# A change to a kernel

A Trainium2 kernel in raw Bass. Each change is traced through the code before it is run; then its result is given, and at the end why.

## The inputs

From the reference program:

~~~python
kernel_name = 'mk_perceiver_d1_seqx_r4_2cc050'
~~~

The reference program's inputs, by name, type and shape:

~~~text
x: float32 [128, 32, 256]
ctx_1024: float32 [128, 257, 256]
L0_xattn_w_sim: float32 [768]
L0_xattn_b_sim: float32 [1]
L0_xattn_W_qv: float32 [1024, 256]
L0_xattn_b_qv: float32 [256]
L0_attn_A: float32 [256, 16, 16]
L0_attn_Bp: float32 [256, 16]
L0_attn_Cp: float32 [256, 16]
L0_attn_Dp: float32 [256]
L0_attn_Wg: float32 [256, 256]
L0_attn_bg: float32 [256]
L0_attn_gamma: float32 [256]
L0_attn_beta: float32 [256]
L0_ffn_fast_b: float32 [16, 16]
L0_ffn_w_fc: float32 [1024, 256]
L0_ffn_w_proj: float32 [256, 1024]
L0_ffn_u: float32 [1024, 16]
L0_ffn_v: float32 [16, 256]
L0_ffn_gate: float32 []
~~~

## The kernel

This version passes the check below. Parts that the changes do not touch are left out, as marked.

~~~python
from contextlib import ExitStack
import numpy as np
import concourse.bass as bass
from concourse import mybir
F32 = mybir.dt.float32
F32R = mybir.dt.float32r
ALU = mybir.AluOpType
ACT = mybir.ActivationFunctionType
AX = mybir.AxisListType
P = 128
EPS = 1e-5
def at_least(eng, sem, count):
    if isinstance(count, int) and count <= 0:
        return
    eng.wait_ge(sem, count)
def known(eng, count):
    return count if isinstance(count, int) else eng.snap(eng.to_reg(count))
def own_waits(eng, ident_made):
    eng.wait_ge(ident_made, 2)
def perceiver_layer(nc, x, ctx, w_sim, b_sim, W_qv, b_qv, A, Bp, Cp, Dp, Wg, bg, gamma, beta,
                    fast_b, w_fc, w_proj, u, v, gate, out):
    BATCH, L, D = x.shape
    J = ctx.shape[1]
    JT = (J - 1) // P
    KD = D // P
    NB = P // L
    GROUPS = BATCH // NB
    N = A.shape[1]
    HID = w_fc.shape[0]
    MT = HID // P
    RANK = u.shape[1]
    CQ = D // NB
    CH = 4
    TOK = CH * P
    CHUNKS = GROUPS // CH
    LAG = L - 1
# ... lines 37 to 39 left out
    gated_dram = nc.dram_tensor("gated_tokens", [BATCH * L, D], F32, kind="Internal").ap()
    scan_dram = nc.dram_tensor("scan_tokens", [BATCH * L, D], F32, kind="Internal").ap()
    SHIFTS = 8
    impulse_dram = nc.dram_tensor("impulse", [D, SHIFTS, 2 * L], F32, kind="Internal").ap()
    def row(vector):
        return vector.rearrange("(a n) -> a n", a=1)
    def everywhere(vector):
        return bass.AP(tensor=vector.tensor, offset=vector.offset, ap=[[0, P]] + [list(d) for d in vector.ap])
    with ExitStack() as whole:
        def sb(name, shape, dt=F32, scope=whole):
            return scope.enter_context(nc.sbuf_tensor(name, shape, dt))
        def ps(name, scope, shape=(P, 512)):
            return scope.enter_context(nc.psum_tensor(name, list(shape), F32))
        def sem(name):
            return whole.enter_context(nc.semaphore(name))
        resid = sb("resid", [P, GROUPS, D])
        scan_x = sb("scan_x", [P, BATCH, CQ])
        toeplitz = sb("toeplitz", [P, CQ, P])
# ... lines 58 to 98 left out
        def magnitudes(dve, scale, w, loaded):
            dve.wait_ge(loaded, 16)
            dve.tensor_reduce(scale, w, AX.X, ALU.add, apply_absolute_value=True).then_inc(sums_done, 1)
        def scales(dve, scale, width, columns, nth):
            dve.wait_ge(sums_done, nth)
            dve.tensor_scalar(scale, scale, 1.0 / width, 1e-5, ALU.mult, ALU.max).then_inc(scales_done, 1)
            dve.wait_ge(scales_done, nth)
            for i, half in enumerate((0.5, -0.5)):
                ins = dve.tensor_scalar(thresholds[:, i, columns], scale, half, None, ALU.mult)
            ins.then_inc(thresholds_done, 1)
        def ternary(dve, i, nth):
            w = fc_in[:, i, :] if i < MT else proj_in[:, i - MT, :]
            b = below[:, 0:D] if i < MT else below[:, :]
            dve.wait_ge(thresholds_done, nth)
            at_least(dve, ternary_done, i)
            dve.tensor_scalar(b, w, thresholds[:, 1, i:i + 1], None, ALU.is_lt).then_inc(below_done, 1)
            dve.wait_ge(below_done, i + 1)
            dve.scalar_tensor_tensor(out=w, in0=w, scalar=thresholds[:, 0, i:i + 1], in1=b,
                                     op0=ALU.is_gt, op1=ALU.subtract).then_inc(ternary_done, 1)
        def scan_load(sp, first_group, groups):
            for q in range(NB):
                rows = gated_dram[bass.ds(first_group * P, groups * P), :]
                src = bass.AP(tensor=rows.tensor, offset=rows.offset + q * CQ,
                              ap=[[D, L], [L * D, groups * NB], [1, CQ]])
                sp.dma_start(scan_x[q * L:(q + 1) * L, bass.ds(first_group * NB, groups * NB), :],
                             src).then_inc(scan_loaded, 16)
        with ExitStack() as one:
# ... lines 126 to 128 left out
            SQUARES = KD * N * N
# ... lines 130 to 148 left out
            bsim_all = sb("bsim_all", [P, 1], scope=s1)
            own_batch = sb("own_batch", [P, NB], scope=s1)
            hc = [sb(f"hc{p}", [P, D], scope=s1) for p in range(2)]
            hc_probT = [sb(f"hc_probT{p}", [P, 2, 2, P], scope=s1) for p in range(2)]
            hcwT = sb("hcwT", [P, KD, P], scope=s1)
            prob = [sb(f"prob{p}", [P, J], scope=s1) for p in range(2)]
            pick = sb("pick", [P, NB], scope=s1)
            hbT = sb("hbT", [P, KD, P], scope=s1)
            hcqT = sb("hcqT", [P, KD, P], scope=s1)
            hc_hi, hc_lo, hcq_hi, hcq_lo = (sb(n, [P, KD, P], F32R, scope=s1) for n in ("hc_hi", "hc_lo", "hcq_hi", "hcq_lo"))
            hb_hi, hb_lo, hq_hi, hq_lo = (sb(n, [P, KD, P], F32R, scope=s1) for n in ("hb_hi", "hb_lo", "hq_hi", "hq_lo"))
            z = sb("z", [P, D], scope=s1)
            zT = sb("zT", [P, KD, P], scope=s1)
            gate_in, dots = (y_in[:, i, :] for i in range(2))
            hq = xn[:, 0, :]
            gated = [sb(f"gated{p}", [P, D], scope=s1) for p in range(2)]
            bn1 = sb("bn1", [P, 6], scope=s1)
            mv1 = sb("mv1", [P, 2], scope=s1)
            ve1 = sb("ve1", [P, 1], scope=s1)
            rstd1 = sb("rstd1", [P, 1], scope=s1)
            bn2 = sb("bn2", [P, 6], scope=s1)
            mv2 = sb("mv2", [P, 2], scope=s1)
            ve2 = sb("ve2", [P, 1], scope=s1)
            rstd2 = sb("rstd2", [P, 1], scope=s1)
            nmr2 = sb("nmr2", [P, 1], scope=s1)
            s1_dot = [sb(f"s1_dot{p}", [P, 1], scope=s1) for p in range(2)]
            neg_max = sb("neg_max", [P, 1], scope=s1)
            row_sum = sb("row_sum", [P, 1], scope=s1)
            row_rec = sb("row_rec", [P, 1], scope=s1)
            best = sb("best", [P, 1], scope=s1)
            bestT = sb("bestT", [P, L], scope=s1)
            neg_top = sb("neg_top", [P, 1], scope=s1)
            top_e = sb("top_e", [P, 1], scope=s1)
            top_eT = sb("top_eT", [P, L], scope=s1)
            top_sum = sb("top_sum", [P, 1], scope=s1)
            top_rec = sb("top_rec", [P, 1], scope=s1)
            c_sb = sb("c_sb", [P, KD, N], scope=s1)
            d_sb = sb("d_sb", [P, KD], scope=s1)
            impulse = sb("impulse_sb", [P, KD, 2 * L], scope=s1)
            turn_ps = [ps(f"turn_ps{i}", s1) for i in range(2)]
            score_ps = ps("score_ps", s1)
            side_ps = ps("side_ps", s1)
            att_ps = ps("att_ps", s1)
            feat_ps = ps("feat_ps", s1)
            qv_ps = ps("qv_ps", s1)
            gate_ps = ps("gate_ps", s1)
            w1_ps = att_ps[:, 256:256 + D]
            gate_th = gate_ps[:, 256:256 + D]
            consts_loaded = sem("consts_loaded")
            w1_loaded = sem("w1_loaded")
            late_loaded = sem("late_loaded")
            states_in = sem("states_in")
            x_loaded = [sem(f"x_loaded{p}") for p in range(2)]
            ctx_loaded = [sem(f"ctx_loaded{p}") for p in range(2)]
            end_loaded = [sem(f"end_loaded{p}") for p in range(2)]
            masks_made = sem("masks_made")
            zeroed = sem("zeroed")
            wg_turned = sem("wg_turned")
            wgT_ready = sem("wgT_ready")
            ends_turned = sem("ends_turned")
            endsT_ready = sem("endsT_ready")
            bn1_done, mv1_done, ve1_done, rstd1_done = (sem(n) for n in ("bn1_done", "mv1_done", "ve1_done", "rstd1_done"))
            bn2_done, mv2_done, ve2_done, rstd2_done = (sem(n) for n in ("bn2_done", "mv2_done", "ve2_done", "rstd2_done"))
            hc_ready = sem("hc_ready")
            dot_done = sem("dot_done")
            w1_placed = sem("w1_placed")
            nmr2_done = sem("nmr2_done")
            bqv_added = sem("bqv_added")
            side_turned = sem("side_turned")
            side_copied = sem("side_copied")
            hcwT_ready = sem("hcwT_ready")
            ctx_turned = sem("ctx_turned")
            ctxT_copied = sem("ctxT_copied")
            end_placed = sem("end_placed")
            scored = sem("scored")
            neg_max_ready = sem("neg_max_ready")
            best_ready = sem("best_ready")
            bestT_ready = sem("bestT_ready")
            neg_top_ready = sem("neg_top_ready")
            exp_done = sem("exp_done")
            row_rec_ready = sem("row_rec_ready")
            prob_ready = sem("prob_ready")
            top_done = sem("top_done")
            top_rec_ready = sem("top_rec_ready")
            pick_ready = sem("pick_ready")
            pooled = sem("pooled")
            attended = sem("attended")
            hq_ready = sem("hq_ready")
            hb_ready = sem("hb_ready")
            hq_turned = sem("hq_turned")
            hcqT_ready = sem("hcqT_ready")
            hc_hi_ready, hc_lo_ready = sem("hc_hi_ready"), sem("hc_lo_ready")
            hb_hi_ready, hb_lo_ready = sem("hb_hi_ready"), sem("hb_lo_ready")
            hq_hi_ready, hq_lo_ready = sem("hq_hi_ready"), sem("hq_lo_ready")
            hcq_hi_ready, hcq_lo_ready = sem("hcq_hi_ready"), sem("hcq_lo_ready")
            wqv_hi_ready, wqv_lo_ready = sem("wqv_hi_ready"), sem("wqv_lo_ready")
            projected = sem("projected")
            x1_ready = sem("x1_ready")
            z_ready = sem("z_ready")
            beta_added = sem("beta_added")
            z_turned = sem("z_turned")
            zT_ready = sem("zT_ready")
            gate_summed = sem("gate_summed")
            gate_in_ready = sem("gate_in_ready")
            tanh_done = sem("tanh_done")
            gated_ready = sem("gated_ready")
            v_next_ready = sem("v_next_ready")
            state_kept = sem("state_kept")
            imp_dot = sem("imp_dot")
            imp_sum = sem("imp_sum")
            imp_first = sem("imp_first")
            impulse_ready = sem("impulse_ready")
            impulse_stored = sem("impulse_stored")
            CONSTS = 2
            LATE = 7
            STATE_LOADS = 3
            STATE_COUNTS = {1: (0,), 2: (1, 2), 3: (3, 4)}
            assert GROUPS - 2 + 1 == L - 1
            FIRST = 4
            def software_pipeline(eng, step):
                for i in range(FIRST):
                    step(i, 0, STATE_COUNTS.get(i, ()))
                with eng.Fori(FIRST // 2, GROUPS // 2 - 1) as pair:
                    for k in range(2):
                        step(pair * 2, k, (pair * 2 + k + 1,))
                for i in range(GROUPS - 2, GROUPS + 2):
                    step(i, 0, ())
            def stages(base, k):
                g = base + k
                if isinstance(g, int):
                    return g, g % 2, g < GROUPS, 1 <= g <= GROUPS, g >= 2
                return g, k, True, True, True
            def min_groups(g):
                return min(g, GROUPS) if isinstance(g, int) else g
            def sixteen(base, k, back):
                if isinstance(base, int):
                    return 16 * ((base + k - back) // 2 + 1)
                return base * 8 + 16 * ((k - back) // 2 + 1)
            block = one.enter_context(nc.Block())
            @block.sync
            def _(sp):
                def load_x(g, p):
                    sp.dma_start(resid[:, bass.ds(g, 1), :].rearrange("p a d -> p (a d)"),
                                 x_tok[bass.ds(g * P, P), :]).then_inc(x_loaded[p], 16)
                def load_ctx(g, p):
                    sp.dma_start(ctxn[p][:, :, :, :],
                                 ctx[bass.ds(g * NB, NB), 0:J - 1, :].rearrange("b (q t) d -> q b t d", t=JT)
                                 ).then_inc(ctx_loaded[p], 16)
                def load_end(g, p):
                    rows = ctx[bass.ds(g * NB, NB), J - 1, :]
                    src = bass.AP(tensor=rows.tensor, offset=rows.offset, ap=[[J * D, NB], [0, L], [1, D]])
                    sp.dma_start(ctx_end[p][:, :], src).then_inc(end_loaded[p], 16)
                load_x(0, 0)
                sp.dma_start(w1_all[:, :], everywhere(w_sim[0:D])).then_inc(w1_loaded, 16)
                sp.dma_start(bsim_all[:, :], everywhere(b_sim)).then_inc(w1_loaded, 16)
                load_ctx(0, 0)
                sp.dma_start(ends[:, :], ctx[:, J - 1, :]).then_inc(consts_loaded, 16)
                sp.dma_start(w23[:, :, :], bass.AP(tensor=w_sim.tensor, offset=D, ap=[[1, P], [D, 2], [P, KD]]),
                             allow_slow_non_contiguous=True).then_inc(consts_loaded, 16)
                load_end(0, 0)
                load_x(1, 1)
                load_ctx(1, 1)
                load_end(1, 1)
                sp.dma_start(wqv_raw, W_qv.rearrange("(k p) n -> p k n", p=P)).then_inc(late_loaded, 16)
                sp.dma_start(wg_in[:, :, :], Wg.rearrange("(k p) n -> p k n", p=P)).then_inc(late_loaded, 16)
                sp.dma_start(bqv_all[:, :], everywhere(b_qv)).then_inc(late_loaded, 16)
                sp.dma_start(bg_all[:, :], everywhere(bg)).then_inc(late_loaded, 16)
                sp.dma_start(beta_all[:, :], everywhere(beta)).then_inc(late_loaded, 16)
                sp.dma_start(gamma_all[:, :], everywhere(gamma)).then_inc(late_loaded, 16)
                sp.dma_start(d_sb[:, :], Dp.rearrange("(k p) -> p k", p=P),
                             allow_slow_non_contiguous=True).then_inc(late_loaded, 16)
                sp.dma_start(a_sb[:, :, :], A.rearrange("(k p) n m -> p k (n m)", p=P)).then_inc(states_in, 16)
                sp.dma_start(states[:, :, 0, :], Bp.rearrange("(k p) n -> p k n", p=P)).then_inc(states_in, 16)
                sp.dma_start(c_sb[:, :, :], Cp.rearrange("(k p) n -> p k n", p=P)).then_inc(states_in, 16)
                def step(base, k, _):
                    g, p, has_a, has_b, has_c = stages(base, k)
                    inside = not isinstance(g, int)
                    if inside or g + 2 < GROUPS:
                        at_least(sp, hc_ready, g + 1)
                        load_x(g + 2, p)
                        at_least(sp, attended, g + 1)
                        load_ctx(g + 2, p)
                        at_least(sp, hq_ready, g + 1)
                        load_end(g + 2, p)
                    if has_c:
                        at_least(sp, gated_ready, g - 1)
                        sp.dma_start(gated_dram[bass.ds((g - 2) * P, P), :], gated[p][:, :]
                                     ).then_inc(gated_stored[p], 16)
                for i in range(2):
                    step(i, 0, ())
                def scan_load_pair(base):
                    sp.wait_ge(gated_stored[0], base * 8 - 16)
                    sp.wait_ge(gated_stored[1], base * 8 - 16)
                    scan_load(sp, base - 4, 2)
                def body(base):
                    step(base, 0, ())
                    if not isinstance(base, int) or base >= 4:
                        scan_load_pair(base)
                    step(base, 1, ())
                body(2)
                with sp.Fori(FIRST // 2, GROUPS // 2 - 1) as pair:
                    body(pair * 2)
                def toeplitz_load(q):
                    for first in range(0, L, SHIFTS):
                        src = bass.AP(tensor=impulse_dram.tensor, offset=q * CQ * SHIFTS * 2 * L + LAG - first,
                                      ap=[[2 * L - 1, SHIFTS], [SHIFTS * 2 * L, CQ], [1, L]])
                        sp.dma_start(toeplitz[q * L + first:q * L + first + SHIFTS, :, q * L:(q + 1) * L], src
                                     ).then_inc(toeplitz_loaded, 16)
                step(GROUPS - 2, 0, ())
                scan_load_pair(GROUPS - 2)
                sp.wait_ge(impulse_ready, 1)
                for c in range(KD):
                    sp.dma_start(impulse_dram[c * P:(c + 1) * P, :, :],
                                 impulse[:, c, :].unsqueeze(1).broadcast_to([P, SHIFTS, 2 * L])).then_inc(impulse_stored, 16)
                sp.dma_start(fc_in[:, :, :], w_fc.rearrange("(m p) d -> p m d", p=P)).then_inc(fc_loaded, 16)
                sp.dma_start(proj_in[:, :, :], w_proj.rearrange("(k p) h -> p k h", p=P)).then_inc(proj_loaded, 16)
                sp.wait_ge(impulse_stored, 16 * KD)
                sp.wait_ge(zeroed, FIRST)
                toeplitz_load(0)
                toeplitz_load(1)
                step(GROUPS - 1, 0, ())
                scan_load_pair(GROUPS)
                toeplitz_load(2)
                toeplitz_load(3)
                step(GROUPS, 0, ())
                sp.wait_ge(scan_loaded, 16 * NB * (GROUPS // 2 - 1))
                sp.wait_ge(gated_stored[0], 16 * (GROUPS // 2))
                scan_load(sp, GROUPS - 2, 1)
                step(GROUPS + 1, 0, ())
            @block.tensor
            def _(pe):
                pe.wait_ge(ident_made, 2)
                def turn_context(g, p, b):
                    at_least(pe, ctxT_copied, g * 4 + b - 1)
                    for c in range(KD):
                        for t in range(JT):
                            mm = pe.transpose(turn_ps[b % 2][:, (c * JT + t) * P:(c * JT + t + 1) * P],
                                              ctxn[p][:, b, t, c * P:(c + 1) * P], ident[:, :])
                    mm.then_inc(ctx_turned, 1)
                def project(parts, row, first=False, last=False):
                    hi, lo = parts
                    for part, w in ((hi, wqv_hi), (hi, wqv_lo), (lo, wqv_hi)):
                        for c in range(KD):
                            mm = pe.matmul(qv_ps[:, 0:D], part[:, c, :], w[:, row * KD + c, :],
                                           start=(first and part is hi and w is wqv_hi and c == 0),
                                           stop=(last and part is lo and c == KD - 1))
                    return mm
                def step(base, k, _):
                    g, p, has_a, has_b, has_c = stages(base, k)
                    o = 1 - p
                    if has_a or has_b:
                        at_least(pe, side_copied, g)
                        if has_a:
                            at_least(pe, hc_ready, g + 1)
                            for c in range(KD):
                                mm = pe.transpose(side_ps[:, c * P:(c + 1) * P], hc[p][:, c * P:(c + 1) * P], ident[:, :])
                        if has_b:
                            at_least(pe, prob_ready, g)
                            for t in range(JT):
                                mm = pe.transpose(side_ps[:, 256 + t * P:256 + (t + 1) * P],
                                                  prob[o][:, t * P:(t + 1) * P], ident[:, :])
                        mm.then_inc(side_turned, 1)
                    if has_a:
                        at_least(pe, ctx_loaded[p], sixteen(base, k, 0))
                        turn_context(g, p, 0)
                        turn_context(g, p, 1)
                        if isinstance(g, int) and g == 0:
                            pe.wait_ge(consts_loaded, 16 * CONSTS)
                            for c in range(KD):
                                mm = pe.transpose(feat_ps[:, c * P:(c + 1) * P], ends[:, c * P:(c + 1) * P], ident[:, :])
                            mm.then_inc(ends_turned, 1)
                    if has_b:
                        if isinstance(g, int) and g == 1:
                            pe.wait_ge(endsT_ready, 1)
                        at_least(pe, pick_ready, g)
                        at_least(pe, hq_hi_ready, g - 1)
                        at_least(pe, hq_lo_ready, g - 1)
                        for c in range(KD):
                            mm = pe.matmul(feat_ps[:, 256 + c * NB:256 + (c + 1) * NB], hc[o][:, c * P:(c + 1) * P],
                                           pick[:, :], start=True, stop=True)
                        mm.then_inc(pooled, 1)
                        at_least(pe, side_copied, g + 1)
                        at_least(pe, hq_ready, g - 1)
                        at_least(pe, dot_done, min_groups(g + 1))
                        for t in range(JT):
                            for b in range(NB):
                                mm = pe.matmul(att_ps[b * L:(b + 1) * L, 0:D], hc_probT[p][:, 1, t, b * L:(b + 1) * L],
                                               ctxn[o][:, b, t, :], start=(t == 0), stop=(t == JT - 1))
                        mm.then_inc(attended, 1)
                    if has_a:
                        turn_context(g, p, 2)
                        turn_context(g, p, 3)
                    if has_c:
                        if isinstance(g, int) and g == 2:
                            pe.wait_ge(wgT_ready, 1)
                        at_least(pe, z_ready, g - 1)
                        for c in range(KD):
                            mm = pe.transpose(gate_ps[:, 256 + c * P:256 + (c + 1) * P], z[:, c * P:(c + 1) * P],
                                              ident[:, :])
                        mm.then_inc(z_turned, 1)
                    if has_b:
                        at_least(pe, hb_ready, g)
                        at_least(pe, hq_ready, g)
                        for c in range(KD):
                            mm = pe.transpose(feat_ps[:, c * P:(c + 1) * P], hq[:, c * P:(c + 1) * P], ident[:, :])
                        mm.then_inc(hq_turned, 1)
                        if isinstance(g, int) and g == 1:
                            pe.wait_ge(late_loaded, 16 * LATE)
                            for e in range(KD):
                                for c in range(KD):
                                    mm = pe.transpose(gate_ps[:, (c * KD + e) * P:(c * KD + e + 1) * P],
                                                      wg_in[:, e, c * P:(c + 1) * P], ident[:, :])
                            mm.then_inc(wg_turned, 1)
                            pe.wait_ge(wqv_lo_ready, 1)
                        at_least(pe, hc_hi_ready, g)
                        at_least(pe, hc_lo_ready, g)
                        at_least(pe, x1_ready, g - 1)
                        project((hc_hi, hc_lo), 0, first=True)
                    if has_a:
                        at_least(pe, ctxT_copied, g * 4 + 4)
                        at_least(pe, end_placed, g + 1)
                        at_least(pe, hcwT_ready, g + 1)
# ... lines 471 to 482 left out
                    if has_b:
# ... lines 484 to 491 left out
                        project((hcq_hi, hcq_lo), 2, last=True).then_inc(projected, 1)
                software_pipeline(pe, step)
            @block.scalar
            def _(act):
                act.wait_ge(w1_loaded, 16 * 2)
                act.copy(w1_ps, w1_all[:, :]).then_inc(w1_placed, 1)
                def step(base, k, _):
                    g, p, has_a, has_b, has_c = stages(base, k)
                    o = 1 - p
                    def turned_context(b):
                        at_least(act, ctx_turned, g * 4 + b + 1)
                        act.copy(ctxT[:, b, :, 0:J - 1], turn_ps[b % 2][:, :].rearrange("p (k j) -> p k j", k=KD)
                                 ).then_inc(ctxT_copied, 1)
# ... lines 505 to 509 left out
                    if has_a or has_b:
# ... lines 511 to 514 left out
                        at_least(act, attended, g - 2)
                        first, last = (0 if has_a else 1), (2 if has_b else 1)
                        act.copy(hc_probT[p][:, first:last, :, :],
                                 side_ps[:, first * 256:last * 256].rearrange("p (f k t) -> p f k t", f=last - first, k=2)
# ... lines 519 to 578 left out
                    if isinstance(g, int) and g == 0:
                        act.wait_ge(late_loaded, 16 * LATE)
                        act.copy(wqv_hi, wqv_raw).then_inc(wqv_hi_ready, 1)
                software_pipeline(act, step)
            @block.gpsimd
            def _(pool):
# ... lines 585 to 587 left out
                pool.wait_ge(ident_made, 1)
                pool.affine_select(out=ident[:, :], in_=ident[:, :], compare_op=ALU.not_equal, fill=1.0, base=0,
                                   pattern=[[-1, P]], channel_multiplier=1).then_inc(ident_made, 1)
                pool.wait_ge(masks_made, 1)
# ... lines 592 to 596 left out
                def inverse_deviation(dst, src, ready, made, count):
                    at_least(pool, ready, count)
                    pool.tensor_tensor(dst, src, neg_half[:, 0:1], ALU.pow).then_inc(made, 1)
                def state_product(count):
                    at_least(pool, state_kept, count)
                    state = states[:, :, bass.ds(count, 1), :].rearrange("p k a n -> p k (a n)")
                    pool.tensor_tensor(v_next[:, :, :, :],
                                       a_sb[:, :, :].rearrange("p k (n m) -> p k m n", n=N),
                                       state.unsqueeze(2).broadcast_to([P, KD, N, N]),
                                       ALU.mult).then_inc(v_next_ready, 1)
                def low_part(lo, full, hi, hi_ready, lo_ready, count):
                    at_least(pool, hi_ready, count)
                    at_least(pool, projected, count - 1)
                    pool.tensor_tensor(lo, full, hi.bitcast(F32), ALU.subtract).then_inc(lo_ready, 1)
                def add_bqv(g):
                    at_least(pool, hc_ready, g + 1)
                    r = resid[:, bass.ds(g, 1), :].rearrange("p a d -> p (a d)")
                    pool.tensor_tensor(r, r, bqv_all[:, :], ALU.add).then_inc(bqv_added, 1)
                def step(base, k, state_steps):
                    g, p, has_a, has_b, has_c = stages(base, k)
                    inside = not isinstance(g, int)
                    o = 1 - p
                    if has_a:
                        if not inside and g == 0:
                            pool.wait_ge(endsT_ready, 1)
                        at_least(pool, scored, g)
                        pool.tensor_copy(ctxT[:, :, :, J - 1],
                                         endsT[:, :, bass.ds(g * NB, NB)].rearrange("p k b -> p b k")
                                         ).then_inc(end_placed, 1)
                    if has_b:
                        low_part(hc_lo[:, :, :], hc_probT[o][:, 0, :, :], hc_hi[:, :, :], hc_hi_ready, hc_lo_ready, g)
                    if has_c:
                        at_least(pool, z_ready, g - 2)
                        inverse_deviation(rstd2[:, :], ve2[:, :], ve2_done, rstd2_done, g - 1)
                    if inside or g + 1 < GROUPS:
                        at_least(pool, hc_ready, g + 1)
                        inverse_deviation(rstd1[:, :], ve1[:, :], ve1_done, rstd1_done, g + 2)
                    if has_c:
                        at_least(pool, z_ready, g - 1)
                        r = resid[:, bass.ds(g - 2, 1), :].rearrange("p a d -> p (a d)")
                        pool.tensor_tensor(r, r, beta_all[:, :], ALU.add).then_inc(beta_added, 1)
                    if not inside and g == 1:
                        pool.wait_ge(states_in, 16 * STATE_LOADS)
                    for s in state_steps[:1]:
                        state_product(s)
                    if not inside and g == GROUPS - 2:
                        pool.wait_ge(state_kept, L - 1)
                        w = states[:, :, 0:L, :]
                        pool.tensor_tensor(w, w, c_sb[:, :, :].unsqueeze(2).broadcast_to([P, KD, L, N]), ALU.mult
                                           ).then_inc(imp_dot, 1)
                    if not inside and g == 0:
                        pool.wait_ge(late_loaded, 16 * LATE)
                        add_bqv(0)
                    if inside or g + 1 < GROUPS:
                        add_bqv(g + 1)
                    if has_b:
                        low_part(hb_lo[:, :, :], hbT[:, :, :], hb_hi[:, :, :], hb_hi_ready, hb_lo_ready, g)
                        low_part(hcq_lo[:, :, :], hcqT[:, :, :], hcq_hi[:, :, :], hcq_hi_ready, hcq_lo_ready, g)
                    for s in state_steps[1:]:
                        state_product(s)
                    if not inside and g < FIRST:
                        part = CQ // FIRST
                        pool.memset(toeplitz[:, g * part:(g + 1) * part, :], 0.0).then_inc(zeroed, 1)
                inverse_deviation(rstd1[:, :], ve1[:, :], ve1_done, rstd1_done, 1)
                pool.memset(impulse[:, :, :], 0.0)
                software_pipeline(pool, step)
            @block.vector
            def _(dve):
# ... lines 665 to 690 left out
                def state_sum(count):
                    at_least(dve, v_next_ready, count + 1)
                    dve.tensor_reduce(states[:, :, bass.ds(count + 1, 1), :].rearrange("p k a n -> p k (a n)"),
                                      v_next[:, :, :, :], AX.X, ALU.add).then_inc(state_kept, 1)
                def impulse_response():
                    dve.wait_ge(imp_dot, 1)
                    dve.wait_ge(zeroed, FIRST)
                    dve.tensor_reduce(impulse[:, :, LAG:LAG + L], states[:, :, 0:L, :], AX.X, ALU.add).then_inc(imp_sum, 1)
                    dve.wait_ge(imp_sum, 1)
                    dve.scalar_tensor_tensor(out=impulse[:, :, LAG], in0=d_sb[:, :], scalar=1.0, in1=impulse[:, :, LAG],
                                             op0=ALU.add, op1=ALU.add).then_inc(imp_first, 1)
                    dve.wait_ge(imp_first, 1)
                    dve.tensor_scalar(impulse[:, :, LAG:LAG + L], impulse[:, :, LAG:LAG + L], 0.5, None, ALU.mult).then_inc(impulse_ready, 1)
                def step(base, k, state_steps):
                    g, p, has_a, has_b, has_c = stages(base, k)
                    inside = not isinstance(g, int)
                    o = 1 - p
# ... lines 708 to 712 left out
                    if has_c:
# ... lines 714 to 728 left out
                        dve.tensor_scalar(ve2[:, :], mv2[:, 1:2], EPS, None, ALU.add).then_inc(ve2_done, 1)
                    if inside or g + 1 < GROUPS:
                        at_least(dve, x_loaded[o], sixteen(base, k, -1))
                        layer_norm1(g + 1, o, g + 1)
                    if has_c:
# ... lines 734 to 736 left out
                    if has_b:
# ... lines 738 to 744 left out
                        at_least(dve, attended, g)
                        at_least(dve, end_loaded[o], sixteen(base, k, 1))
                        at_least(dve, hq_turned, g - 1)
                        dve.scalar_tensor_tensor(out=hq[:, :], in0=ctx_end[o][:, :], scalar=prob[o][:, J - 1:J],
                                                 in1=att_ps[:, 0:D], op0=ALU.mult, op1=ALU.add).then_inc(hq_ready, 1)
                    if inside or g + 1 < GROUPS:
                        normalise1(g + 1, o, g + 1)
                    if has_b:
# ... lines 753 to 797 left out
                    if has_c:
                        at_least(dve, tanh_done, g - 1)
                        at_least(dve, gated_stored[p], sixteen(base, k, 4))
                        dve.scalar_tensor_tensor(out=gated[p][:, :], in0=gate_th, scalar=1.0, in1=z[:, :],
                                                 op0=ALU.add, op1=ALU.mult).then_inc(gated_ready, 1)
                    for s in state_steps[1:]:
                        state_sum(s)
                    if isinstance(g, int) and g == GROUPS - 2:
                        impulse_response()
                    if isinstance(g, int) and g == GROUPS:
                        magnitudes(dve, fc_scale[:, :], fc_in[:, :, :], fc_loaded)
                dve.wait_ge(x_loaded[0], 16)
                layer_norm1(0, 0, 0)
                normalise1(0, 0, 0)
                dve.wait_ge(masks_made, 2)
                software_pipeline(dve, step)
        bn_y_done, mv_y_done, ve_y_done, rstd_y_done = (sem(n) for n in ("bn_y_done", "mv_y_done", "ve_y_done", "rstd_y_done"))
        bn_x_done, mv_x_done, ve_x_done, rstd_x_done = (sem(n) for n in ("bn_x_done", "mv_x_done", "ve_x_done", "rstd_x_done"))
# ... lines 816 to 822 left out
        def half(h):
            return range(h * CH // 2, (h + 1) * CH // 2)
        def res(c, r):
            return resid[:, bass.ds(c * CH + r, 1), :].rearrange("p a d -> p (a d)")
        def y_of(c):
            return (y_in, y_second)[c % 2]
        def y_sums(dve, c, rows):
            if 0 in rows:
                dve.wait_ge(y_loaded[c % 2], 16 * (c // 2 + 1))
            at_least(dve, mv_y_done, c)
            for r in rows:
                ins = dve.bn_stats(bn_y[:, r, :], y_of(c)[:, r, :])
            if CH - 1 in rows:
                ins.then_inc(bn_y_done, 1)
        def y_moments(dve, c):
            dve.wait_ge(bn_y_done, c + 1)
            at_least(dve, centred, min(2 * c, 2))
            at_least(dve, neg_mean_y_done, c - 1)
            for r in range(CH):
                ins = dve.bn_aggr(mv_y[:, r, :], bn_y[:, r, :])
            ins.then_inc(mv_y_done, 1)
            dve.wait_ge(mv_y_done, c + 1)
            at_least(dve, rstd_y_done, c)
            dve.tensor_scalar(ve_y[:, :], mv_y[:, :, 1], EPS, None, ALU.add).then_inc(ve_y_done, 1)
        def centre_first(dve):
            dve.wait_ge(mv_y_done, 1)
            for h in range(2):
                for r in half(h):
                    ins = dve.scalar_tensor_tensor(out=y_in[:, r, :], in0=y_in[:, r, :], scalar=mv_y[:, r, 0:1],
                                                   in1=gamma_all[:, :], op0=ALU.subtract, op1=ALU.mult)
                ins.then_inc(centred, 1)
        def lower_y(pool, c):
            pool.wait_ge(mv_y_done, c + 1)
            at_least(pool, yc_done, 2 * c - 2)
            pool.tensor_tensor(neg_mean_y[:, :], mv_y[:, :, 0], minus_one[:, :], ALU.mult).then_inc(neg_mean_y_done, 1)
        def centre_y(act, c, h):
            act.wait_ge(neg_mean_y_done, c)
            for r in half(h):
                ins = act.activation(y_of(c)[:, r, :], y_of(c)[:, r, :], ACT.Identity, bias=neg_mean_y[:, r:r + 1], scale=1.0)
            ins.then_inc(yc_done, 1)
        def times_gamma(pool, c, h):
            pool.wait_ge(yc_done, 2 * (c - 1) + h + 1)
            part = y_of(c)[:, h * CH // 2:(h + 1) * CH // 2, :]
            pool.tensor_tensor(part, part, gamma_all[:, :].unsqueeze(1).broadcast_to([P, CH // 2, D]), ALU.mult
                               ).then_inc(centred, 1)
        def add_y(dve, c, h):
            dve.wait_ge(centred, 2 * c + h + 1)
            dve.wait_ge(rstd_y_done, c + 1)
            for r in half(h):
                ins = dve.scalar_tensor_tensor(out=res(c, r), in0=y_of(c)[:, r, :], scalar=rstd_y[:, r:r + 1],
                                               in1=res(c, r), op0=ALU.mult, op1=ALU.add)
            ins.then_inc(x2_done, 1)
        def x_sums(dve, c):
            dve.wait_ge(x2_done, 2 * c + 2)
            at_least(dve, mv_x_done, c)
            for r in range(CH):
                ins = dve.bn_stats(bn_x[:, r, :], res(c, r))
            ins.then_inc(bn_x_done, 1)
        def x_moments(dve, c):
            dve.wait_ge(bn_x_done, c + 1)
            at_least(dve, xn_done, min(c, 1))
            at_least(dve, neg_mean_x_done, c - 1)
            for r in range(CH):
                ins = dve.bn_aggr(mv_x[:, r, :], bn_x[:, r, :])
            ins.then_inc(mv_x_done, 1)
            dve.wait_ge(mv_x_done, c + 1)
            at_least(dve, rstd_x_done, c)
            dve.tensor_scalar(ve_x[:, :], mv_x[:, :, 1], EPS, None, ALU.add).then_inc(ve_x_done, 1)
        def norm_first(dve):
            dve.wait_ge(rstd_x_done, 1)
            for r in range(CH):
                ins = dve.tensor_scalar(xn[:, r, :], res(0, r), mv_x[:, r, 0:1], rstd_x[:, r:r + 1],
                                        ALU.subtract, ALU.mult)
            ins.then_inc(xn_done, 1)
        def norm_x(act, c, h):
            act.wait_ge(shift_x_done, c)
            act.wait_ge(x_turned, c)
            for r in half(h):
                ins = act.activation(xn[:, r, :], res(c, r), ACT.Identity, bias=shift_x[:, r:r + 1],
                                     scale=rstd_x[:, r:r + 1])
            if h == 1:
                ins.then_inc(xn_done, 1)
        def deviation_y(pool, c):
            pool.wait_ge(ve_y_done, c + 1)
            at_least(pool, x2_done, 2 * c)
            pool.tensor_tensor(rstd_y[:, :], ve_y[:, :], neg_half[:, 0:CH], ALU.pow).then_inc(rstd_y_done, 1)
        def deviation_x(pool, c):
            pool.wait_ge(ve_x_done, c + 1)
            at_least(pool, xn_done, c)
            pool.tensor_tensor(rstd_x[:, :], ve_x[:, :], neg_half[:, 0:CH], ALU.pow).then_inc(rstd_x_done, 1)
        def lower_x(pool, c):
            pool.wait_ge(mv_x_done, c + 1)
            pool.tensor_tensor(neg_mean_x[:, :], mv_x[:, :, 0], minus_one[:, :], ALU.mult).then_inc(neg_mean_x_done, 1)
            pool.wait_ge(neg_mean_x_done, c)
            pool.wait_ge(rstd_x_done, c + 1)
            pool.tensor_tensor(shift_x[:, :], neg_mean_x[:, :], rstd_x[:, :], ALU.mult).then_inc(shift_x_done, 1)
        with ExitStack() as two:
# ... lines 920 to 930 left out
            EARLY = 2 * CH * NB
            y_turned = sb("y_turned", [P, CQ // NB, P], scope=two)
            y_early = sb("y_early", [P, EARLY, CQ], scope=two)
            LATE = BATCH - EARLY
# ... lines 935 to 956 left out
            BANK = 4
            W_LOADS = 4
            SCANS = CQ // BANK
            TURNS = 2 * MT * KD // BANK + MT // BANK + 1
            block = two.enter_context(nc.Block())
            @block.sync
            def _(sp):
                sp.wait_ge(gated_stored[1], 16 * (GROUPS // 2))
                scan_load(sp, GROUPS - 1, 1)
                sp.dma_start(u_in[:, :, :], u.rearrange("(m p) r -> p m r", p=P)).then_inc(w_loaded, 16)
                sp.dma_start(v_in[:, :], v).then_inc(w_loaded, 16)
# ... lines 968 to 970 left out
                def store_scan(source, first, batches, done):
                    for q in range(NB):
                        dst = bass.AP(tensor=scan_dram.tensor, offset=first * L * D + q * CQ,
                                      ap=[[D, L], [L * D, batches], [1, CQ]])
                        sp.dma_start(dst, source[q * L:(q + 1) * L, first:first + batches, :]).then_inc(done, 16)
# ... lines 976 to 987 left out
            def _(pool):
                pool.memset(minus_lo[0:P // 2, :], 0.0)
                pool.memset(minus_lo[P // 2:P, :], -1.0).then_inc(minus_lo_made, 1)
                pool.wait_ge(minus_lo_made, 1)
                pool.memset(minus_one[:, :], -1.0).then_inc(minus_one_made, 1)
                pool.memset(ones[:, :], 1.0).then_inc(ones_made, 1)
                deviation_y(pool, 0)
                deviation_x(pool, 0)
            @block.tensor
            def _(pe):
# ... lines 998 to 1004 left out
                for bank in range(SCANS // 4):
# ... lines 1006 to 1010 left out
                    mm.then_inc(early_turned, 1)
                pe.wait_ge(scan_loaded, 16 * NB * (GROUPS // 2 + 1))
                for j in range(CQ):
                    bank = j // BANK
# ... lines 1015 to 1099 left out
            def _(dve):
# ... lines 1101 to 1120 left out
                for q in range(4):
                    for part in range(2):
                        if q % 2 == 0:
                            ins = dve.tensor_copy(u_parts[:, :, q, part, :], u_hi[:, :, :].bitcast(F32))
                        else:
                            ins = dve.tensor_tensor(u_parts[:, :, q, part, :], u_scaled[:, :, :],
                                                    u_hi[:, :, :].bitcast(F32), ALU.subtract)
# ... lines 1128 to 1152 left out
        with ExitStack() as three:
# ... lines 1154 to 1157 left out
            SQ = 4
# ... lines 1159 to 1183 left out
            BEHIND = 3
            def has(c, ahead=0):
                return 0 <= c + ahead < CHUNKS
            def tile(c, m):
                return c * MT + m
# ... lines 1189 to 1191 left out
                def load_y(c):
                    at_least(sp, x2_done, 2 * (c - 1))
                    sp.dma_start(y_of(c)[:, :, :], scan_dram[c * TOK:(c + 1) * TOK, :].rearrange("(r p) d -> p r d", p=P)
                                 ).then_inc(y_loaded[c % 2], 16)
# ... lines 1196 to 1206 left out
                def turn_in(c):
                    at_least(pe, xn_done, c + 1)
                    at_least(pe, xn_lo_done, c)
                    at_least(pe, lr_done, c)
                    for k in range(KD):
                        for r in range(CH):
                            mm = pe.transpose(xt_ps[k][:, r * P:(r + 1) * P], xn[:, r, k * P:(k + 1) * P], ident[:, :])
                    mm.then_inc(x_turned, 1)
                def low_rank(c):
                    at_least(pe, xn_hi_done, c + 1)
                    at_least(pe, xn_lo_done, c + 1)
                    for k in range(KD):
                        for i, part in enumerate((xn_hi, xn_lo)):
                            mm = pe.matmul(lr_ps[:, :], low_in[:, k, :], part[:, c, k, :], start=(k == 0 and i == 0),
                                           stop=(k == KD - 1 and i == 1))
                    mm.then_inc(lr_summed, 1)
                def hidden(c, m):
                    at_least(pe, sq_done, tile(c, m) - 1)
                    for k in range(KD):
                        for i, part in enumerate((xn_hi, xn_lo)):
                            pe.matmul(fc_ps[m % 2][:, :], fc_T[:, k, m * P:(m + 1) * P], part[:, c, k, :],
                                      start=(k == 0 and i == 0), stop=False)
                    if m == 0:
                        at_least(pe, lr_done, c + 1)
                    pe.matmul(fc_ps[m % 2][:, :], low_out[:, m * P:(m + 1) * P], lr_parts[:, c % 2, :], start=False, stop=True
                              ).then_inc(fc_summed, 1)
# ... lines 1233 to 1261 left out
                def split_hi(c):
                    at_least(act, x_turned, c + 1)
                    for k in range(KD):
                        ins = act.copy(xn_hi[:, c, k, :], xt_ps[k][:, :])
                    ins.then_inc(xn_hi_done, 1)
                def low_rank_hi(c):
                    at_least(act, lr_summed, c + 1)
                    at_least(act, lr_done, c)
                    act.copy(lr_hi[:, :], lr_ps[:, :]).then_inc(lr_hi_done, 1)
                def relu_tile(c, m):
                    at_least(act, fc_summed, tile(c, m) + 1)
                    at_least(act, sq_done, tile(c, m) - 1)
                    act.activation(relu[m % 2], fc_ps[m % 2][:, :], ACT.Relu, scale=fc_square[:, m:m + 1]
                                   ).then_inc(relu_done, 1)
                def square_hi(c, m):
                    at_least(act, sq_done, tile(c, m) + 1)
                    at_least(act, proj_tile, tile(c, m) + 1 - MT)
                    at_least(act, sq_lo_done, tile(c, m) + 1 - MT)
                    act.copy(sq_hi[:, m, :], sq[m % SQ]).then_inc(sq_hi_done, 1)
# ... lines 1281 to 1303 left out
                def square_lo(c, m):
                    at_least(pool, sq_hi_done, tile(c, m) + 1)
                    at_least(pool, proj_tile, tile(c, m) + 1 - MT)
                    pool.tensor_tensor(sq_lo[:, m, :], sq[m % SQ], sq_hi[:, m, :].bitcast(F32), ALU.subtract
                                       ).then_inc(sq_lo_done, 1)
# ... lines 1309 to 1326 left out
                def split_lo(c):
                    at_least(dve, xn_hi_done, c + 1)
                    for k in range(KD):
                        ins = dve.tensor_tensor(xn_lo[:, c, k, :], xt_ps[k][:, :], xn_hi[:, c, k, :].bitcast(F32),
                                                ALU.subtract)
                    ins.then_inc(xn_lo_done, 1)
                def low_rank_parts(c):
                    at_least(dve, lr_hi_done, c + 1)
                    at_least(dve, fc_summed, (c - 1) * MT)
                    dve.scalar_tensor_tensor(out=lr_parts[:, c % 2, :], in0=lr_hi[:, :].bitcast(F32), scalar=minus_lo[:, 0:1],
                                             in1=lr_ps[:, :], op0=ALU.mult, op1=ALU.add).then_inc(lr_done, 1)
                def square(c, m):
                    at_least(dve, relu_done, tile(c, m) + 1)
                    at_least(dve, sq_hi_done, tile(c, m) + 1 - SQ)
                    at_least(dve, sq_lo_done, tile(c, m) + 1 - SQ)
                    dve.scalar_tensor_tensor(out=sq[m % SQ], in0=fc_ps[m % 2][:, :], scalar=0.0, in1=relu[m % 2],
                                             op0=ALU.max, op1=ALU.mult).then_inc(sq_done, 1)
                def result(c, h):
                    bank = proj_ps[c % 2][h][:, :].rearrange("p (r d) -> p r d", r=2)
                    part = resid[:, c * CH + 2 * h:c * CH + 2 * h + 2, :]
                    at_least(dve, proj_tile, (c + 1) * MT)
                    dve.tensor_tensor(bank, bank, proj_scale_all[:, :].unsqueeze(1).broadcast_to([P, 2, D]), ALU.mult
                                      ).then_inc(out_scaled, 1)
                    at_least(dve, out_scaled, 2 * c + h + 1)
                    dve.tensor_tensor(part, bank, part, ALU.add).then_inc(out_ready, 1)
# ... lines 1352 to 1375 left out
_INS = ['x', 'ctx_1024', 'L0_xattn_w_sim', 'L0_xattn_b_sim', 'L0_xattn_W_qv', 'L0_xattn_b_qv', 'L0_attn_A',
        'L0_attn_Bp', 'L0_attn_Cp', 'L0_attn_Dp', 'L0_attn_Wg', 'L0_attn_bg', 'L0_attn_gamma', 'L0_attn_beta',
        'L0_ffn_fast_b', 'L0_ffn_w_fc', 'L0_ffn_w_proj', 'L0_ffn_u', 'L0_ffn_v', 'L0_ffn_gate']
def kernel(**inputs):
    import concourse.bacc as _bacc
    from concourse.bass_utils import run_bass_kernel_spmd as _run
    nc = _bacc.Bacc("TRN2", target_bir_lowering=False, num_devices=1)
    arrays, args = {}, []
    for name in _INS:
# ... lines 1385 to 1388 left out
        args.append(nc.dram_tensor(f"in_{name}", a.shape, mybir.dt.from_np(a.dtype), kind="ExternalInput").ap())
    shape = inputs['x'].shape
    args.append(nc.dram_tensor("out_0", shape, F32, kind="ExternalOutput").ap())
# ... lines 1392 to 1395 left out
~~~

## The check

Each version is built for the chip and then run in the instruction-level simulator with its race detector on. The run must end, and the outputs must be finite and agree with the reference within bounds. A version can fail by a data race, a semaphore race, a deadlock, NaN or inf, wrong values, a read of memory that it has not written, or a refusal by the build. The simulator fills memory that was never written with NaN and refuses most reads of bytes that still belong to an earlier tile.

## Change 1, to the kernel above

~~~diff
--- before.py
+++ after.py
@@ -266,13 +266,8 @@
             assert GROUPS - 2 + 1 == L - 1
             FIRST = 4
             def software_pipeline(eng, step):
-                for i in range(FIRST):
-                    step(i, 0, STATE_COUNTS.get(i, ()))
-                with eng.Fori(FIRST // 2, GROUPS // 2 - 1) as pair:
-                    for k in range(2):
-                        step(pair * 2, k, (pair * 2 + k + 1,))
-                for i in range(GROUPS - 2, GROUPS + 2):
-                    step(i, 0, ())
+                for i in range(GROUPS + 2):
+                    step(i, 0, STATE_COUNTS.get(i, (i + 1,) if i < GROUPS - 2 else ()))
             def stages(base, k):
                 g = base + k
                 if isinstance(g, int):
@@ -344,10 +339,10 @@
                     step(base, 0, ())
                     if not isinstance(base, int) or base >= 4:
                         scan_load_pair(base)
-                    step(base, 1, ())
+                    step(base + 1, 0, ())
                 body(2)
-                with sp.Fori(FIRST // 2, GROUPS // 2 - 1) as pair:
-                    body(pair * 2)
+                for base in range(FIRST, GROUPS - 2, 2):
+                    body(base)
                 def toeplitz_load(q):
                     for first in range(0, L, SHIFTS):
                         src = bass.AP(tensor=impulse_dram.tensor, offset=q * CQ * SHIFTS * 2 * L + LAG - first,
~~~

### Trace

1. The diff, hunk by hunk.
   - Hunk 1, `software_pipeline`: four static steps, a runtime `Fori` of pairs and four closing steps become one Python loop over `range(GROUPS + 2)`. The third argument becomes `STATE_COUNTS.get(i, (i + 1,) if i < GROUPS - 2 else ())`. It touches every engine that calls `software_pipeline` (PE, ACT, Pool, DVE), and through `state_steps` the semaphores `v_next_ready` and `state_kept` and the buffers `v_next` and `states`.
   - Hunk 2, sync queue: `step(base, 1, ())` becomes `step(base + 1, 0, ())`, and the `Fori` becomes `for base in range(FIRST, GROUPS - 2, 2)`. It touches `x_loaded`, `ctx_loaded`, `end_loaded`, `gated_stored`, `scan_loaded` and their buffers.

2. Sizes. `toeplitz_load(0)` to `(3)` and the literal `g * 4 + b` give NB = 4, so L = 128 / 4 = 32. `assert GROUPS - 2 + 1 == L - 1` gives GROUPS = 32. FIRST = 4.

3. Which trips run. Before: i = 0..3, then pairs 2..14, so g = 4..29, then i = 30..33. After: i = 0..33. The set and order of g are the same. On the sync queue the old bases were 4, 6, ..., 28, and `range(4, 30, 2)` gives 4, 6, ..., 28. These match too.

4. Does the static form change the flags? For g = 4..29, `stages` now returns `g % 2`, `g < 32`, `1 <= g <= 32`, `g >= 2`. Everything is true and p equals the old k, since the old base was even. `inside` becomes False, so the guards decide: `g + 2 < GROUPS` at g = 29 is 31 < 32, true; `g + 1 < GROUPS` is true. The special cases `g == 0`, `g == 1`, `g == 2`, `g == GROUPS - 2`, `g == GROUPS` and `g < FIRST` do not fall in 4..29. Nothing is gained or lost there in the printed lines.

5. Do the counts agree? For g = 5 with back = 0, `sixteen(5, 0, 0)` = 16 * (5 // 2 + 1) = 48. The old form at base 4, k = 1 gave 4 * 8 + 16 * (1 // 2 + 1) = 48. For back = 4, g = 5: new 16 * (1 // 2 + 1) = 16; old 32 + 16 * (-3 // 2 + 1) = 32 - 16 = 16. For back = -1, g = 4: new 16 * (5 // 2 + 1) = 48; old 32 + 16 * (1 // 2 + 1) = 48. The waits are equal. `scan_load_pair(4)` waits for 4 * 8 - 16 = 16 on both stores and loads from group 0; base 28 waits for 208 and loads from group 24. These are the old values.

6. State lists, trip by trip. `STATE_COUNTS = {1: (0,), 2: (1, 2), 3: (3, 4)}`.
   - i = 1, 2, 3: (0,), (1, 2), (3, 4), as before.
   - i = 4: (5,); the old pair form gave base + k + 1 = 5. i = 29: (30,), as before.
   - i = 30..33: (), as before.
   - i = 0: key 0 is absent from the dictionary. Before, the default was (). Now the default is (i + 1,) because 0 < 30, so the list is (1,). This trip differs.

7. Question: what does the Pool do with (1,) at g = 0? In its step, `for s in state_steps[:1]: state_product(s)` calls `state_product(1)`. Its first line is `at_least(pool, state_kept, count)`, which emits a wait for `state_kept` >= 1, since 1 is not <= 0. This comes before any other `state_product`: in program order the call `state_product(0)` belongs to i = 1, later on the same in-order queue.

8. Who can raise `state_kept`? The printed increment is in `state_sum`, on the `tensor_reduce` into `states[..., count + 1, ...]`. Before it stands `at_least(dve, v_next_ready, count + 1)`. The smallest count is 0, so every `state_sum` needs `v_next_ready` >= 1. The only printed increment of `v_next_ready` is on the `tensor_tensor` at the end of `state_product`, behind the Pool's wait. So `v_next_ready` stays 0, and `state_kept` stays 0.
   The DVE's own loop over `state_steps[:1]` is in left-out lines of step, but wherever it lies, any `state_sum` it reaches needs `v_next_ready` >= 1, and the smallest value that could help has no source. The cycle does not depend on that line.

9. Does the Pool reach this wait? Before it at g = 0 stand `endsT_ready` >= 1, the `end_placed` copy, `hc_ready` >= 1 and `ve1_done` >= 2. `hc_ready` comes from `normalise1(0, 0, 0)`, left out in body, and `ve1_done` 2 from `layer_norm1(1, ...)` in DVE step 0. Neither needs `v_next_ready` unless the left-out DVE `state_sum(1)` stands ahead, in which case DVE waits for `v_next_ready` >= 2 and the Pool still never supplies it. Either way the Pool stops in step 0.

10. What follows for the others. With the Pool stopped at g = 0, `add_bqv(0)` is not issued, the first `toeplitz` memset does not raise `zeroed`, and `end_placed` stays at 1. The sync queue needs `zeroed` >= FIRST = 4, and DVE and PE need `rstd2_done`, `hc_lo_ready` and the like from Pool step 1. No engine can finish the block.

11. Does something else show first? `state_product(1)` would read `states` slot 1 before any write, and before `states_in` >= 48, which is only waited for at g == 1. That read never starts, because the wait ahead of it is never met. The other accesses before the stop keep their old waits, by steps 4 and 5. Code size grows by the unrolling, but SBUF and PSUM allocations are untouched; the Trainium skill gives no limit on a program's length that this would meet.

12. Weighing. The unrolled loops reproduce flags, parities and counts for g = 1..33. The one difference is the default for i = 0, which puts `state_product(1)` ahead of `state_product(0)`. The Pool waits for `state_kept` >= 1, the DVE can raise it only after `v_next_ready` >= 1, and that comes only from the waiting Pool. This is a certain cycle on every schedule, so the forecast is a deadlock.

Verdict before the run: it deadlocks (chance of passing: 2 in 100).

### Result

The version deadlocked.

~~~text
DeadlockException: Deadlock detected!
simulate(): machine quiescent with 12 timeline(s) still parked — deadlock:
  Core 0: PL waits for DVE, DVE waits for PL.
  Core 0: PL is stuck at I-5353 (TensorTensor, kernel.py:598): state_kept (Sem190) is 0 and must be >= 1. DVE I-6116 (TensorReduce, kernel.py:688) would add 1, but DVE is stuck at it; 31 more instructions would add to it.
  Core 0: DVE is stuck at I-6116 (TensorReduce, kernel.py:688): v_next_ready (Sem189) is 0 and must be >= 2. PL I-5353 (TensorTensor, kernel.py:598) would add 1, but PL is stuck at it; 31 more instructions would add to it.
  Core 0: PE is stuck at I-479 (Matmult, kernel.py:403): prob_ready (Sem159) is 0 and must be >= 1. DVE I-6129 (TensorScalarPtr, kernel.py:784) would add 1, but comes 7 instructions after I-6116, where DVE is stuck; 31 more instructions would add to it.
  Core 0: SP is stuck at I-75 (DMACopy, kernel.py:289): attended (Sem164) is 0 and must be >= 1. PE I-505 (Matmult, kernel.py:430) would add 1, but comes 22 instructions after I-479, where PE i
~~~

## Trying a fix

Steps 6 to 9 found it: PL's `state_kept` >= 1 and DVE's `v_next_ready` >= 2 are the two waits of the list (1,) at i = 0; PE and SP are parked behind DVE. The message is cut at PE. The default must be empty below FIRST.

~~~diff
--- before.py
+++ after.py
@@ -268,5 +268,5 @@
             def software_pipeline(eng, step):
                 for i in range(GROUPS + 2):
-                    step(i, 0, STATE_COUNTS.get(i, (i + 1,) if i < GROUPS - 2 else ()))
+                    step(i, 0, STATE_COUNTS.get(i, (i + 1,) if FIRST <= i < GROUPS - 2 else ()))
             def stages(base, k):
                 g = base + k
~~~

At i = 0 the list is empty again, so `state_product(0)` at i = 1 comes first and `state_kept` climbs 1 to 31 without a gap, which meets the wait for L - 1 = 31. Trips 4 to 29 still get (i + 1,), and the loops stay unrolled. The risk is a left-out line that treats an integer g differently from a loop value between 4 and 29; the printed flags and counts agree, so a pass is likely. Chance of passing: 92 in 100.

The patched version passed the check.

The run confirms that the default of change 1 at i = 0 made the cycle and that the unrolled loops pass (not run on a chip). The patch cures the fault, adds no order and gives up nothing of the change. No other printed place has the slip. "The default must be empty below FIRST" is too wide: `STATE_COUNTS` has keys 1, 2 and 3, so the default is used there only at i = 0. The climb of `state_kept` to 31 also rests on the DVE's left-out loop over `state_steps[:1]`; the message agrees with such a loop, since it counts I-6116 and 31 more instructions that add to `state_kept`.

## Why change 1 failed

The rule comes from the code: each semaphore's only printed producer stands behind the other wait on its own engine's queue, so a state count may come only after the one below it. Before the change, key 0 fell to the default `()` in the static loop over `range(FIRST)`, and the count base + k + 1 was formed only from trip 4 on. A chip would hang too (not run): the Trainium skill's page "Debugging Trainium Hangs" names an unsatisfiable set of semaphore waits as a cause.

The trace in hindsight. The forecast was right. Step 6 decided it by listing the state counts trip by trip; steps 7 and 8 closed the cycle. One detail of step 10 is false: Pool raises `rstd2_done` under `has_c`, which is first true at g = 2, so it comes from Pool step 2 and not from step 1; `hc_lo_ready` does come from step 1, and the verdict does not rest on this. Step 9 left open where `state_sum(1)` stands in the left-out DVE lines, and covered both cases. The message settles it: DVE is stuck in that call, while Pool did reach its own wait. The pass of the patched version, which differs only in `FIRST <= i`, supports steps 3 to 5, that the unrolling itself keeps the flags and counts. The early read of `states` slot 1 in step 11 is absent from the patched version, since Pool step 0 makes no state call there.

To carry over. When peeled and runtime-loop trips are merged into one Python loop, list the per-trip argument for every index, above all those that a dictionary lookup used to leave to its default. A stray count that reaches two engines waiting on each other's semaphores can close a cycle at the first trip.
